# A change to a kernel

A Trainium2 kernel in Tile for eight cores. Each change is traced through the code before it is run; then its result is given, and at the end why.

## The inputs

From the reference program:

~~~python
kernel_name = 'mk_xattn_ffn_d1_seqx_r4_667386'
~~~

The reference program's inputs, by name, type and shape, before any split over the cores:

~~~text
x: bfloat16 [64, 256, 256]
ctx_768: bfloat16 [64, 77, 192]
L0_xattn_Wq: bfloat16 [256, 512]
L0_xattn_Wk: bfloat16 [192, 512]
L0_xattn_Wv: bfloat16 [192, 512]
L0_xattn_Wo: bfloat16 [512, 256]
L0_xattn_bo: bfloat16 [256]
L0_ffn_sim_matrix: bfloat16 [256, 16]
L0_ffn_gates: bfloat16 [16]
L0_ffn_q_proj: bfloat16 [16, 256, 64]
L0_ffn_k_proj: bfloat16 [16, 256, 64]
L0_ffn_v_proj: bfloat16 [16, 256, 64]
L0_ffn_o_proj: bfloat16 [16, 64, 256]
~~~

## The kernel

This version passes the check below.

~~~python
import concourse.bass as bass
from concourse import mybir
from concourse.masks import make_identity
from concourse.replica_groups import get_cc_xor_peer_info
BF = mybir.dt.bfloat16
F32 = mybir.dt.float32
AF = mybir.ActivationFunctionType
ALU = mybir.AluOpType
AX = mybir.AxisListType
ENG = mybir.EngineType
NB = 8
NC = 8
EPS = 1e-5
PERIOD = 8
LOW = 3000
def input_shard_spec():
    return {
        "x": (("core_a", "core_b", "hbm"), None, None),
        "ctx_768": (("core_a", "core_b", "hbm"), None, None),
    }
def kernel(tc, ins, outs):
    nc = tc.nc
    out = outs[0][:]
    ins = {k: v[:] for k, v in ins.items()}
    x_d, ctx_d = ins["x"], ins["ctx_768"]
    V, S, G, T = nc.vector, nc.scalar, nc.gpsimd, nc.tensor
    with (
        tc.sbuf_pool(name="const", bufs=1) as cp,
        tc.sbuf_pool(name="work", bufs=2) as wp,
        tc.tile_pool(name="dram", bufs=2, space=bass.MemoryType.DRAM) as dp,
        tc.psum_pool(name="psbig", bufs=2) as pb,
        tc.psum_pool(name="psone", bufs=2) as po,
        tc.psum_pool(name="psacc", bufs=2) as pa,
    ):
        recv = cp.tile([128, NB, NC - 1, 2, 256], BF, name="recv")
        xin = [cp.tile([128, 2, 256], BF, name=f"xin{b}") for b in range(NB)]
        cin = [cp.tile([77, 192], BF, name=f"cin{b}") for b in range(NB)]
        def load_x(b):
            nc.sync.dma_start(out=xin[b][:], in_=x_d[b].rearrange("(k p) c -> p k c", p=128))
        def load_c(b):
            nc.sync.dma_start(out=cin[b][:], in_=ctx_d[b])
        wq = cp.tile([128, 2, 512], BF, name="wq")
        wk = cp.tile([96, 2, 512], BF, name="wk")
        wv = cp.tile([96, 2, 512], BF, name="wv")
        wo = cp.tile([128, 4, 256], BF, name="wo")
        wqk = cp.tile([128, 8, 4, 128], BF, name="wqk")
        wvf = cp.tile([128, 8, 4, 64], BF, name="wvf")
        wst = wp.tile([128, 2, 8, 4, 64], BF, name="wst", tag="xw")
        wop = cp.tile([128, 8, 256], BF, name="wop")
        sraw = cp.tile([128, 4, 16], BF, name="sraw")
        bo = cp.tile([128, 256], BF, name="bo")
        gts = cp.tile([128, 16], BF, name="gts")
        load_x(0)
        nc.scalar.dma_start(out=cin[0][:], in_=ctx_d[0])
        nc.scalar.dma_start(out=wk[:], in_=ins["L0_xattn_Wk"].rearrange("(k p) n -> p k n", p=96))
        nc.sync.dma_start(out=wq[:], in_=ins["L0_xattn_Wq"].rearrange("(k p) n -> p k n", p=128))
        nc.scalar.dma_start(out=wv[:], in_=ins["L0_xattn_Wv"].rearrange("(k p) n -> p k n", p=96))
        nc.sync.dma_start(out=wo[:], in_=ins["L0_xattn_Wo"].rearrange("(k p) n -> p k n", p=128))
        nc.sync.dma_start(out=bo[:], in_=ins["L0_xattn_bo"].unsqueeze(0).broadcast_to([128, 256]))
        load_x(1)
        load_c(1)
        for i in range(2):
            nc.sync.dma_start(
                out=sraw[64 * i : 64 * i + 64],
                in_=ins["L0_ffn_sim_matrix"].rearrange("(p k) e -> p k e", k=4),
            )
        nc.sync.dma_start(out=gts[:], in_=ins["L0_ffn_gates"].unsqueeze(0).broadcast_to([128, 16]))
        for j, nm in enumerate(("q", "k", "v")):
            src = ins[f"L0_ffn_{nm}_proj"].rearrange("(m i) (p k) d -> i p m (k d)", i=2, k=4)
            for i in range(2):
                dst = wvf if j == 2 else wst[:, j]
                nc.sync.dma_start(
                    out=dst[64 * i : 64 * i + 64].rearrange("p m k d -> p m (k d)"), in_=src[i]
                )
        nc.sync.dma_start(
            out=wop[:], in_=ins["L0_ffn_o_proj"].rearrange("e d c -> (e d) c").rearrange("(m p) c -> p m c", p=128)
        )
        for b in range(2, NB):
            load_x(b)
            load_c(b)
        ident = cp.tile([128, 128], BF, name="ident")
        make_identity(nc, ident[:])
        cmask = cp.tile([128, 128], BF, name="cmask")
        G.memset(cmask[:], 0.0)
        G.affine_select(
            out=cmask[:], in_=cmask[:], compare_op=ALU.is_ge, fill=-1.0e30, base=0,
            pattern=[[-1, 128]], channel_multiplier=1,
        )
        sel = cp.tile([128, 4, 77], BF, name="sel")
        for g in range(2):
            V.tensor_copy(
                sel[64 * g : 64 * g + 64],
                ident[64 * g : 64 * g + 64, 64 * g : 64 * g + 4].unsqueeze(2).broadcast_to([64, 4, 77]),
            )
        mhalf = cp.tile([128, 16], F32, name="mhalf")
        G.memset(mhalf[:], -0.5)
        nmw = [cp.tile([128, 2, 128], BF, name=f"nmw{i}") for i in range(2)]
        qtf = [cp.tile([128, 256], BF, name=f"qtf{i}") for i in range(2)]
        ktf = [cp.tile([128, 256], BF, name=f"ktf{i}") for i in range(2)]
        vx = [cp.tile([77, 8, 65], BF, name=f"vx{i}") for i in range(2)]
        rwp = [cp.tile([128, 2, 128], BF, name=f"rwp{i}") for i in range(2)]
        for i in range(2):
            G.memset(nmw[i][:], 0.0)
            G.memset(qtf[i][64:128], 0.0)
            G.memset(ktf[i][64:128], 0.0)
            G.memset(vx[i][:], 1.0)
            G.memset(rwp[i][:], 0.0)
        sn = cp.tile([128, 4, 16], BF, name="sn")
        sig = cp.tile([128, 16], F32, name="sig")
        def prep_gate():
            sq = cp.tile([128, 64], F32, name="sq")
            V.tensor_tensor(sq[:], sraw[:].rearrange("p k e -> p (k e)"), sraw[:].rearrange("p k e -> p (k e)"), ALU.mult)
            ones = cp.tile([128, 128], F32, name="ones")
            G.memset(ones[:], 0.5)
            ps = po.tile([128, 64], F32, name="ps_n", tag="one")
            T.matmul(ps[:], ones[:], sq[:], start=True, stop=True)
            nrm = cp.tile([128, 16], F32, name="nrm")
            V.tensor_reduce(nrm[:], ps[:].rearrange("p (k e) -> p e k", k=4), AX.X, ALU.add)
            V.tensor_scalar(nrm[:], nrm[:], 1e-24, None, ALU.max)
            G.tensor_tensor(nrm[:], nrm[:], mhalf[:], ALU.pow)
            sf = cp.tile([128, 4, 16], F32, name="sf")
            V.tensor_tensor(sf[:], sraw[:], nrm[:].unsqueeze(1).broadcast_to([128, 4, 16]), ALU.mult)
            V.tensor_copy(sn[0:64], sf[0:64])
            shi = cp.tile([128, 4, 16], BF, name="shi")
            V.tensor_copy(shi[:], sf[:])
            V.tensor_tensor(sn[64:128], sf[64:128], shi[64:128], ALU.subtract)
            eg = cp.tile([128, 16], F32, name="eg")
            S.activation(eg[:], gts[:], AF.Exp, scale=-1.0)
            V.tensor_scalar(eg[:], eg[:], 1.0, None, ALU.add)
            V.reciprocal(sig[:], eg[:])
        cc_ctx = tc.collective(replica_groups=[list(range(NC))], shared_outs=[recv[:]], sems=NB)
        with cc_ctx as cc:
            def batch(b):
                par = b % 2
                x = xin[b]
                st = wp.tile([128, 2, 6], F32, name="st")
                mv = wp.tile([128, 2, 2], F32, name="mv")
                for t in range(2):
                    V.bn_stats(st[:, t], x[:, t])
                    V.bn_aggr(mv[:, t], st[:, t])
                we = wp.tile([128, 2], F32, name="we")
                r1 = wp.tile([128, 2], F32, name="r1")
                nm1 = wp.tile([128, 2], F32, name="nm1")
                G.tensor_scalar(we[:], mv[:, :, 1], EPS, None, ALU.add)
                G.tensor_tensor(r1[:], we[:], mhalf[:, :2], ALU.pow)
                G.tensor_tensor(nm1[:], mv[:, :, 0], r1[:], ALU.mult)
                G.tensor_scalar(nm1[:], nm1[:], -1.0, None, ALU.mult)
                xn = wp.tile([128, 2, 256], BF, name="xn")
                for t in range(2):
                    G.tensor_scalar(xn[:, t], x[:, t], r1[:, t : t + 1], nm1[:, t : t + 1], ALU.mult, ALU.add)
                xb = wp.tile([128, 2, 256], F32, name="xb", bufs=3)
                G.tensor_tensor(xb[:], x[:], bo[:].unsqueeze(1).broadcast_to([128, 2, 256]), ALU.add)
                yield
                pt = po.tile([96, 2, 128], BF, name="p_ct", tag="one")
                for k in range(2):
                    T.transpose(pt[:, k, :77], cin[b][:, 96 * k : 96 * k + 96], ident[:77, :77])
                ct = wp.tile([96, 2, 77], BF, name="ct")
                S.copy(ct[:], pt[:, :, :77])
                yield
                pk = po.tile([128, 4, 77], F32, name="p_k", tag="one")
                for c in range(4):
                    for k in range(2):
                        T.matmul(pk[:, c], wk[:, k, 128 * c : 128 * c + 128], ct[:, k], start=(k == 0), stop=(k == 1))
                kt = wp.tile([128, 4, 77], BF, name="kt")
                S.copy(kt[:], pk[:])
                pv = po.tile([77, 512], F32, name="p_v", tag="one")
                for k in range(2):
                    T.matmul(pv[:], ct[:, k], wv[:, k], start=(k == 0), stop=(k == 1))
                S.copy(vx[par][:, :, :64], pv[:].rearrange("p (h d) -> p h d", h=8))
                px = po.tile([128, 2, 256], BF, name="p_x", tag="one")
                for t in range(2):
                    for k in range(2):
                        T.transpose(px[:, k, 128 * t : 128 * t + 128], xn[:, t, 128 * k : 128 * k + 128], ident[:])
                xt = wp.tile([128, 2, 256], BF, name="xt")
                S.copy(xt[:], px[:])
                yield
                pq = pb.tile([128, 4, 256], F32, name="p_q", tag="big")
                for c in range(4):
                    for k in range(2):
                        T.matmul(pq[:, c], wq[:, k, 128 * c : 128 * c + 128], xt[:, k], start=(k == 0), stop=(k == 1))
                qt = wp.tile([128, 4, 256], BF, name="qt")
                for c in range(2):
                    S.mul(qt[:, 2 * c : 2 * c + 2], pq[:, 2 * c : 2 * c + 2], 0.125)
                yield
                for t in range(2):
                    if t:
                        yield
                    sm = pb.tile([128, 2, 512], F32, name="p_sm", tag="big")
                    for c in range(4):
                        for g in range(2):
                            T.matmul(
                                sm[:, g, 77 * c : 77 * c + 77],
                                qt[64 * g : 64 * g + 64, c, 128 * t : 128 * t + 128],
                                kt[64 * g : 64 * g + 64, c],
                                start=True, stop=True,
                            )
                    V.tensor_reduce(
                        nmw[par][:, t].rearrange("p (g c) -> p g c", g=2)[:, :, :4],
                        sm[:, :, :308].rearrange("p g (c j) -> p g c j", c=4),
                        AX.X, ALU.max, negate=True,
                    )
                yield
                pn = po.tile([128, 256], BF, name="p_n", tag="one")
                for t in range(2):
                    T.transpose(pn[:, 128 * t : 128 * t + 128], nmw[par][:, t], ident[:])
                nmt = wp.tile([128, 256], BF, name="nmt")
                S.copy(nmt[:], pn[:])
                yield
                ptl = wp.tile([77, 2, 2, 2, 256], BF, name="ptl")
                for hf in range(2):
                    if hf:
                        yield
                    s2 = pb.tile([77, 2, 2, 256], F32, name="p_s2", tag="big")
                    for s in range(2):
                        c = 2 * hf + s
                        for g in range(2):
                            T.matmul(s2[:, g, s], kt[64 * g : 64 * g + 64, c], qt[64 * g : 64 * g + 64, c], start=True, stop=False)
                        for g in range(2):
                            T.matmul(s2[:, g, s], sel[64 * g : 64 * g + 64, c], nmt[64 * g : 64 * g + 64], start=False, stop=True)
                    S.activation(ptl[:, hf], s2[:], AF.Exp)
                yield
                pot = po.tile([128, 4, 256], BF, name="p_ot", tag="one")
                for t in range(2):
                    if t:
                        yield
                    pav = pb.tile([128, 2, 512], F32, name="p_av", tag="big")
                    for h in range(8):
                        c, g = h // 2, h % 2
                        T.matmul(
                            pav[:, h // 4, 65 * (h % 4) : 65 * (h % 4) + 65],
                            ptl[:, c // 2, g, c % 2, 128 * t : 128 * t + 128],
                            vx[par][:, h],
                            start=True, stop=True,
                        )
                    av = pav[:, :, :260].rearrange("p b (h d) -> p b h d", h=4)
                    rs = wp.tile([128, 2, 4], F32, name="rs")
                    V.reciprocal(rs[:], av[:, :, :, 64])
                    o = wp.tile([128, 2, 4, 64], BF, name="o")
                    V.tensor_tensor(o[:], av[:, :, :, :64], rs[:].unsqueeze(3).broadcast_to([128, 2, 4, 64]), ALU.mult)
                    of = o[:].rearrange("p b h d -> p (b h d)")
                    for c in range(4):
                        T.transpose(pot[:, c, 128 * t : 128 * t + 128], of[:, 128 * c : 128 * c + 128], ident[:])
                yield
                ot = wp.tile([128, 4, 256], BF, name="ot")
                S.copy(ot[:], pot[:])
                pw = pa.tile([128, 2, 256], F32, name="p_w", tag="acc")
                for t in range(2):
                    for c in range(4):
                        T.matmul(pw[:, t], ot[:, c, 128 * t : 128 * t + 128], wo[:, c], start=(c == 0), stop=(c == 3))
                x1 = wp.tile([128, 2, 256], F32, name="x1", bufs=3)
                V.tensor_tensor(x1[:], pw[:], xb[:], ALU.add)
                yield
                st2 = wp.tile([128, 2, 6], F32, name="st2")
                mv2 = wp.tile([128, 2, 2], F32, name="mv2")
                for t in range(2):
                    V.bn_stats(st2[:, t], x1[:, t])
                    V.bn_aggr(mv2[:, t], st2[:, t])
                wn = wp.tile([128, 4], F32, name="wn")
                ri = wp.tile([128, 2], F32, name="ri")
                V.tensor_scalar(wn[:, 0:2], mv2[:, :, 1], EPS, None, ALU.add)
                V.reciprocal(ri[:], wn[:, 0:2])
                V.tensor_tensor(ri[:], ri[:], mv2[:, :, 1], ALU.mult)
                V.tensor_scalar(wn[:, 2:4], ri[:], 256.0, 1e-24, ALU.mult, ALU.max)
                rr = wp.tile([128, 4], F32, name="rr")
                G.tensor_tensor(rr[:], wn[:], mhalf[:, :4], ALU.pow)
                h = wp.tile([128, 2, 4, 2, 64], BF, name="h")
                for t in range(2):
                    V.tensor_scalar(h[:, t], x1[:, t].rearrange("p (c k) -> p k c", k=4).unsqueeze(2).broadcast_to([128, 4, 2, 64]), mv2[:, t, 0:1], rr[:, t : t + 1], ALU.subtract, ALU.mult)
                yield
                ph = po.tile([128, 4, 256], BF, name="p_h", tag="one")
                for t in range(2):
                    for k in range(4):
                        T.transpose(ph[:, k, 128 * t : 128 * t + 128], h[:, t, k].rearrange("p i c -> p (i c)"), ident[:])
                ht = wp.tile([128, 4, 256], BF, name="ht")
                S.copy(ht[:], ph[:])
                yield
                pl = po.tile([128, 2, 16], F32, name="p_l", tag="one")
                for t in range(2):
                    for k in range(4):
                        T.matmul(pl[:, t], ht[:, k, 128 * t : 128 * t + 128], sn[:, k], start=(k == 0), stop=(k == 3))
                lg = wp.tile([128, 2, 16], F32, name="lg")
                top = wp.tile([128, 2, 8], F32, name="top")
                for t in range(2):
                    V.scalar_tensor_tensor(lg[:, t], pl[:, t], rr[:, 2 + t : 3 + t], sig[:], ALU.mult, ALU.subtract)
                    V.max(top[:, t], lg[:, t])
                thr = wp.tile([128, 2], F32, name="thr")
                pos = wp.tile([128, 2], F32, name="pos")
                mx = wp.tile([128, 2], F32, name="mx")
                V.scalar_tensor_tensor(thr[:], top[:, :, 0], 0.0, top[:, :, 1], ALU.is_le, ALU.mult)
                V.tensor_scalar(pos[:], top[:, :, 0], 0.0, 1e-37, ALU.is_gt, ALU.mult)
                V.tensor_tensor(thr[:], thr[:], pos[:], ALU.add)
                V.tensor_scalar(mx[:], top[:, :, 0], 0.0, None, ALU.max)
                gd = wp.tile([128, 2, 16], F32, name="gd")
                V.scalar_tensor_tensor(gd[:], lg[:], 0.0, mx[:].unsqueeze(2).broadcast_to([128, 2, 16]), ALU.max, ALU.subtract)
                ge = wp.tile([128, 2, 16], F32, name="ge")
                S.activation(ge[:], gd[:], AF.Exp)
                mk = wp.tile([128, 2, 16], F32, name="mk")
                V.tensor_tensor(mk[:], lg[:], thr[:].unsqueeze(2).broadcast_to([128, 2, 16]), ALU.is_ge)
                V.tensor_tensor(mk[:], mk[:], ge[:], ALU.mult)
                gs = wp.tile([128, 2], F32, name="gs")
                V.tensor_reduce(gs[:], mk[:], AX.X, ALU.add)
                V.reciprocal(gs[:], gs[:])
                V.tensor_tensor(rwp[par][:, :, :16], mk[:], gs[:].unsqueeze(2).broadcast_to([128, 2, 16]), ALU.mult)
                yield
                prw = po.tile([128, 256], BF, name="p_rw", tag="one")
                for t in range(2):
                    T.transpose(prw[:, 128 * t : 128 * t + 128], rwp[par][:, t], ident[:])
                rwt = wp.tile([16, 256], BF, name="rwt")
                V.tensor_copy(rwt[:], prw[:16])
                rwd = dp.tile([16, 256], BF, name="rwd")
                nc.sync.dma_start(out=rwd[:], in_=rwt[:])
                rwb = wp.tile([128, 8, 256], BF, name="rwb")
                rsrc = rwd[:].rearrange("(m i) t -> i m t", i=2)
                for i in range(2):
                    nc.sync.dma_start(
                        out=rwb[64 * i : 64 * i + 64], in_=rsrc[i].unsqueeze(0).broadcast_to([64, 8, 256])
                    )
                yield
                xw = wp.tile([128, 8, 4, 256], BF, name="xw")
                for eng, lo, hi in ((G, 6, 7), (G, 7, 8), (V, 0, 2), (V, 2, 4), (V, 4, 6)):
                    n = hi - lo
                    eng.tensor_tensor(
                        xw[:, lo:hi],
                        ht[:].unsqueeze(1).broadcast_to([128, n, 4, 256]),
                        rwb[:, lo:hi].unsqueeze(2).broadcast_to([128, n, 4, 256]),
                        ALU.mult,
                    )
                yield
                pqk = pa.tile([128, 256], F32, name="p_qk", tag="acc")
                for m in range(8):
                    if m == 4:
                        yield
                    with tc.high_priority(offset=-LOW):
                        for k in range(4):
                            T.matmul(pqk[:], wqk[:, m, k], xw[:, m, k], start=(m + k == 0), stop=(m + k == 10))
                S.mul(qtf[par][0:64], pqk[0:64], 0.125)
                S.copy(ktf[par][0:64], pqk[64:128])
                yield
                pvv = pa.tile([128, 2, 64], F32, name="p_vv", tag="acc")
                for t in range(2):
                    if t:
                        yield
                    with tc.high_priority(offset=-LOW):
                        for m in range(8):
                            for k in range(4):
                                T.matmul(pvv[:, t], xw[:, m, k, 128 * t : 128 * t + 128], wvf[:, m, k], start=(m + k == 0), stop=(m + k == 10))
                vf = wp.tile([128, 2, 2, 64], BF, name="vf")
                S.copy(vf[:], pvv[:].unsqueeze(2).broadcast_to([128, 2, 2, 64]))
                yield
                pss = po.tile([128, 384], F32, name="p_ss", tag="one")
                nms = wp.tile([128, 2], F32, name="nms")
                sums = wp.tile([128, 2], F32, name="sums")
                pr = wp.tile([128, 384], BF, name="pr")
                for t in range(2):
                    w = 128 * (t + 1)
                    sl = slice(128 * t, 128 * t + w)
                    qs = qtf[par][:, 128 * t : 128 * t + 128]
                    if t:
                        T.matmul(pss[:, 128:256], qs, ktf[par][:, :128], start=True, stop=True)
                    T.matmul(pss[:, sl.stop - 128 : sl.stop], qs, ktf[par][:, 128 * t : w], start=True, stop=False)
                    T.matmul(pss[:, sl.stop - 128 : sl.stop], ident[:], cmask[:], start=False, stop=True)
                for t in range(2):
                    w = 128 * (t + 1)
                    sl = slice(128 * t, 128 * t + w)
                    V.tensor_reduce(nms[:, t : t + 1], pss[:, sl], AX.X, ALU.max, negate=True)
                    S.activation(pr[:, sl], pss[:, sl], AF.Exp, bias=nms[:, t : t + 1], accum_out=sums[:, t : t + 1])
                V.reciprocal(sums[:], sums[:])
                for t in range(2):
                    sl = slice(128 * t, 128 * t + 128 * (t + 1))
                    V.tensor_scalar(pr[:, sl], pr[:, sl], sums[:, t : t + 1], None, ALU.mult)
                yield
                ppt = po.tile([128, 384], BF, name="p_pt", tag="one")
                for k in range(3):
                    T.transpose(ppt[:, 128 * k : 128 * k + 128], pr[:, 128 * k : 128 * k + 128], ident[:])
                prt = wp.tile([128, 384], BF, name="prt")
                V.tensor_copy(prt[:], ppt[:])
                yield
                pat = po.tile([128, 256], F32, name="p_at", tag="one")
                v0, v1 = (vf[:, i].rearrange("p i d -> p (i d)") for i in range(2))
                T.matmul(pat[:, :128], v0, prt[:, :128], start=True, stop=True)
                T.matmul(pat[:, 128:], v0, prt[:, 128:256], start=True, stop=False)
                T.matmul(pat[:, 128:], v1, prt[:, 256:], start=False, stop=True)
                at = wp.tile([128, 256], BF, name="at")
                S.copy(at[:], pat[:])
                mix = wp.tile([128, 8, 256], BF, name="mix")
                V.tensor_tensor(mix[:], at[:].unsqueeze(1).broadcast_to([128, 8, 256]), rwb[:], ALU.mult)
                yield
                pop = pa.tile([128, 2, 256], F32, name="p_op", tag="acc")
                for t in range(2):
                  with tc.high_priority(offset=-LOW):
                    for m in range(8):
                        T.matmul(pop[:, t], mix[:, m, 128 * t : 128 * t + 128], wop[:, m], start=(m == 0), stop=(m == 7))
                y = wp.tile([128, 2, 256], BF, name="y", bufs=3)
                V.tensor_tensor(y[:], pop[:], x1[:], ALU.add)
                yield
                exchange(b, y)
            def exchange(b, y):
                if b == 0:
                    cc.wait_entry_barrier(synchronizes=[recv[:]])
                for arm in tc.SwitchCoreId([ENG.Pool, ENG.SP]):
                    r = arm.logical % 8
                    if r:
                        p = get_cc_xor_peer_info(arm.logical, r, node_id_4=arm.node_id_4)
                        cc.remote_dma(
                            recv[:, b, r - 1].rearrange("p k c -> p (k c)"),
                            y[:].rearrange("p k c -> p (k c)"),
                            remote_sem=cc.sems[b], pid=p.peer_pid, routing_id=p.peer_routing_id,
                            dma_engine_mask=p.peer_dma_mask,
                        )
                    else:
                        nc.sync.dma_start(out=out[b].rearrange("(k p) c -> p k c", p=128), in_=y[:])
                        for d in ([b - 1] if b else []) + ([b] if b == NB - 1 else []):
                            n = sum(
                                bin(get_cc_xor_peer_info(arm.logical + q, q, node_id_4=arm.node_id_4).peer_dma_mask).count("1")
                                for q in range(1, 8)
                            )
                            cc.wait_inc(cc.sems[d], n, acquire=[recv[:, d]])
                            for k in range(2):
                                nc.sync.dma_start(
                                    out=out.rearrange("(q b) (k p) c -> b k p q c", b=8, k=2)[d, k, :, 1:8],
                                    in_=recv[:, d, :, k],
                                )
            prep_gate()
            for j in range(2):
                V.tensor_copy(wqk[:, :, :, 64 * j : 64 * j + 64], wst[:, j])
            gens = [batch(b) for b in range(NB)]
            live, step = [], 0
            while gens or live:
                if gens and step % PERIOD == 0:
                    live.append(gens.pop(0))
                step += 1
                for g in list(live):
                    if next(g, "end") == "end":
                        live.remove(g)
~~~

## The check

Each version is built for the chip and then run in the instruction-level simulator with its race detector on. The run must end, and the outputs must be finite and agree with the reference within bounds. A version can fail by a data race, a semaphore race, a deadlock, NaN or inf, wrong values, a read of memory that it has not written, or a refusal by the build. The simulator fills memory that was never written with NaN and refuses most reads of bytes that still belong to an earlier tile. Tile gives a tile its slot at its first write; tiles of one tag take their slots in the order in which the code first writes them, while other ready work may be reordered; a deadlock over slots is found when the kernel is built. The race detector takes semaphore waits and drains, with what follows from them, as order. Queue order serves between TensorE's matmuls and transposes, except in the row-tile case below; on another engine it does not order a compute instruction's write after an earlier compute instruction's read, whatever the distance. It also counts as data races, when nothing orders them, two engines on one PSUM bank and 32-partition quadrant, reads included; two matmuls from different row tiles of one tiling mode into one bank and quadrant; and two Pool instructions in which different Q7 cores both read or both write the same 16 partitions, the cores being counted from each operand's start partition. A wait on an engine's compute instruction covers its earlier compute instructions. Most reads of SBUF or PSUM bytes last written under another tensor's name are refused, padding included.

## Change 1, to the kernel above

~~~diff
--- before.py
+++ after.py
@@ -11,7 +11,7 @@
 NB = 8
 NC = 8
 EPS = 1e-5
-PERIOD = 8
+PERIOD = 2
 LOW = 3000
 def input_shard_spec():
     return {
~~~

### Trace

1. The diff has one hunk: `PERIOD = 8` becomes `PERIOD = 2`. It is read only in `if gens and step % PERIOD == 0`. No shape or operand changes. The trace order of the eight `batch` generators changes, and so does the first-write order of every `wp`, `po`, `pb` and `pa` tag, and of the parity buffers `nmw`, `qtf`, `ktf`, `vx`, `rwp`.

2. Numbering the pieces between yields in `batch`: 0 norm and `xb`; 1 `ct`; 2 `kt`, `vx`, `xt`; 3 `qt`; 4 and 5 `sm`; 6 `nmt`; 7 and 8 `s2`; 9 and 10 `pav`; 11 `pw`, `x1`; 12 `h`; 13 `ht`; 14 gate and `rwp`; 15 `rwb`; 16 `xw`; 17 and 18 `pqk`; 19 and 20 `pvv`; 21 `pss`; 22 `prt`; 23 `mix`; 24 `pop`, `y`; 25 `exchange`. Batch b runs piece s at step 2b+s, older batches first within a step. Formerly it was 8b+s, so about four batches were live; now up to all eight are.

3. Parity buffers: does batch b+2 overwrite before batch b has read? The shift is 4 steps. `nmw` is written at pieces 4 and 5 and read at 6; the next write is at 8, so it holds. `rwp` is written at 14 and read at 15; next write 18, holds. `qtf` and `ktf` are written at 18 and read at 21; next write 22, holds by one step.

4. `vx`: `S.copy(vx[par][:, :, :64], ...)` is piece 2 and `vx[par][:, h]` is read at pieces 9 and 10. Batch 0 writes `vx[0]` at step 2, batch 2 writes it at step 6, and batch 0 reads it at steps 9 and 10. In traced order the last writer before that read is batch 2, so batch 0 would multiply its probabilities by batch 2's values. This is a real wrong-value fault, if the build ever gets to a run.

5. Early slots: does `kt` (2 slots) jam? `kt(2)` at step 6 needs `kt(0)` released by `s2(0,1)` of step 8. Meanwhile `p_k(2)` holds one of two "one" slots; `p_v(2)` and `p_x(2)` pass through the other, giving `xt(2)`. "big" order is `s2(0,0)`, `sm(1,1)`, `pq(2)`, `s2(0,1)`. `pq(2)` holds a slot because `qt(2)` needs `qt(0)`, but `s2(0,1)` takes the other and frees both `kt(0)` and `qt(0)`. The same pattern for batch 3 passes: `p_ot(0)` uses the slot that `p_k(3)` leaves. This front half moves.

6. The "acc" tag, `bufs=2`, carries `p_w` (piece 11), `p_qk` (17), `p_vv` (19) and `p_op` (24). First-write order: step 11 `pw0`; 13 `pw1`; 15 `pw2`; 17 `pqk0`, `pw3`; 19 `pvv0`, `pqk1`, `pw4`; 21 `pvv1`, `pqk2`, `pw5`; 23 `pvv2`, `pqk3`, `pw6`; 24 `pop0`.

7. What frees `pw3`? Only `V.tensor_tensor(x1[:], pw[:], xb[:], ALU.add)` for batch 3. `x1` has `bufs=3`, so `x1(3)` needs the slot of `x1(0)`. The last reader of `x1(0)` is `V.tensor_tensor(y[:], pop[:], x1[:], ALU.add)` in piece 24, which needs `pop0`.

8. Can `pop0` be written first? It follows `pw3` and `pw4` in tag order. `pw3` keeps one slot until `x1(3)`. `pvv0` and `pqk1` may pass through the other. Then `pw4` takes it, and it is freed by `x1(4)`, which waits for `x1(1)`, hence for `pop1`. Now both slots are held, and `pvv1` through `pop0` have none. `x1(3)` waits for `pop0`, and `pop0` waits for a slot: a cycle. If `pw4` were itself held back by something earlier, `pop0` would still stand behind it.

9. Does `tc.high_priority(offset=-LOW)` open a way out? It shifts the priority of the `pqk`, `pvv` and `pop` matmuls downward, while first writes within a tag keep code order, so the cycle remains. Under the old period, `pop0` came at step 24 and `pw3` at step 35, so no such cycle existed.

10. Space, operands and exchange semaphores are untouched: the same tags and sizes, one semaphore per batch, and exchanges still in batch order.

11. Two faults stand: the `vx` overwrite, and the circular wait between the "acc" slots and the three `x1` slots. The second does not depend on timing and is met while slots are assigned at build, before any value is computed. The forecast is a deadlock found by the build.

Verdict before the run: it deadlocks (chance of passing: 2 in 100).

### Result

The version deadlocked.

~~~text
concourse.bass_interp.DeadlockException: Deadlock detected!
Tile xb_851 (needed by I-852, InstTensorTensor from kernel.py::152) is waiting for a slot of tag 'xb' (without tag= or offset=, a tile's tag is its name) of pool 'work' (bufs=3); all of that tag's slots are held by xb_442, xb_545, xb_683.
Tile x1_1324 (needed by I-1325, InstTensorTensor from kernel.py::251) is waiting for a slot of tag 'x1' (without tag= or offset=, a tile's tag is its name) of pool 'work' (bufs=3); all of that tag's slots are held by x1_1097, x1_696, x1_875.
Tile rwb_1550 (needed by I-1551, InstDMACopy from kernel.py::315) is waiting for a slot of tag 'rwb' (without tag= or offset=, a tile's tag is its name) of pool 'work' (bufs=2); all of that tag's slots are held by rwb_1072, rwb_1299.
Tile p_av_1999 (needed by I-2000, InstMatmult from kernel.py::229) is waiting for a slot of tag 'big' of pool 'psbig' (bufs=2); all of that tag's slots are held by p_av_1857, p_s2_1875.
Tile o_1868 (needed by I-1869, InstTensorTensor from kernel.py::239) is waiting for a slot of tag 'o' (without tag= or offset=, a tile's tag is its name) of pool 'work' (bufs=2); all of that tag's slots are held by o_1589, o_1735.
Tile p_vv_1772 (needed by I-1773, InstMatmult from kernel.py::346) is waiting for a slot of tag 'acc' of pool 'psacc' (bufs=2); all of that tag's slots are held by p_w_1315, p_w_1566.
If the tiles on a line above must be live at the same time, raise bufs= for their tag or give some of them another tag.
Core 0, ins I-1064, InstTensorTensor from kernel.py::152 deadlocked waiting for instruction I-852, InstTensorTensor from kernel.py::152 to start in instruction I-1064
Core 0, ins I-1436, InstBNStats from kernel.py::256 deadlocked waiting for instruction I-1325, InstTensorTensor from kernel.py::251 to complete in instruction I-1436
Core 0, ins I-1437, InstBNStatsAggregate from kernel.py::257 deadlocked waiting for instruction I-1436, InstBNStats from kernel.py::256 to complete in instruction I-1437
[cut]
~~~

## Trying a fix

Steps 6 to 8 found it: `p_w_1315` and `p_w_1566` hold "acc", `p_vv_1772` waits, and `x1_1324` waits on three `x1` tiles. Step 4's `vx` overwrite stands too. `PERIOD = 2` outruns the buffers; the repair needs the smallest start distance that all of them hold.

~~~diff
--- before.py
+++ after.py
@@ -12,5 +12,5 @@
 NC = 8
 EPS = 1e-5
-PERIOD = 2
+PERIOD = 5
 LOW = 3000
 def input_shard_spec():
~~~

At distance 5, `x1(0)` is last read at step 24 and `x1(3)` written at 26; `xb(3)` comes at 15, after 11; `vx` is rewritten at 12, after 10; `rwb(2)` at 25, after 23. At most one "acc" tile crosses a yield at a time. A distance of 4 would write `x1(3)` at 23, too early. No space is added. The risk is a race that the new interleaving exposes, which seems small. Chance of passing: 88 in 100.

The patched version passed the check.

The run confirms that batches started five steps apart build and pass; nothing was run on a chip. The patch cures the fault for the check. It gives up part of the change: six live batches instead of eight, against four originally. "A distance of 4 would write `x1(3)` at 23, too early" goes too far: that write could wait for step 24. More slots and `vx` copies are the other place to mend.

## Why change 1 failed

The deciding rule, from the check's text, is that tiles of one tag are first written in code order, so a tile that cannot start holds back every later one of its tag. "one" closes a second arm: `p_h(3)` (step 19) needs `x1(3)` and precedes `p_ss(0)` (step 21). Before the change, period 8 protected these lines: batch 3's `p_w` came at step 35.

On a chip. The build stops while the instructions are being ordered, so no program exists and nothing reaches a chip.

The trace in hindsight. The forecast was right, and steps 6 to 8 decided it. Step 1 says too much: every `wp` tag keeps its first-write order, since its tiles are written in batch order at either period, and the parity buffers are still first written by `G.memset`; of the first-write orders it names, only those of the `po`, `pb` and `pa` tags change. The forecast does not rest on that sentence. The trace missed the "one" arm through `p_h(3)`, and the `xb` jam, which follows from the blocked `x1` adds. Step 5's finding that the front half moves is borne out that far: batches 0 to 2 got their `x1` slots.

Step 4's `vx` overwrite follows from the code but was not run. The patched version does not have it: batch 2 writes `vx[0]` at step 12, after batch 0's last read at step 10.

To carry over. When a software pipeline's start interval shrinks, divide each tile's span from first write to last read by the new interval and compare with its `bufs`. Fixed copies such as `vx` count in place of `bufs`, but there a later write placed before the read gives wrong values instead of a wait. Then check, in code order, whether work blocked on such a slot keeps a shared-tag slot held, or an earlier tile of a shared tag unwritten, ahead of the tile whose work would free it.
